# A change to a kernel

A Trainium2 kernel in Tile. Each change is traced through the code before it is run; then its result is given, and at the end why.

## The inputs

From the reference program:

~~~python
kernel_name = 'mk_cond_resid_d1_seqx_r2_bb4d94'
~~~

The reference program's inputs, by name, type and shape:

~~~text
x: float32 [64, 128, 512]
fside_16xSxS_0: float32 [16, 128, 128]
cond_64: float32 [64, 64]
mask_BxS_bk0: bool [64, 128]
L0_cond_g_in: float32 [512]
L0_cond_null_attn_bias: float32 [16]
L0_cond_Wq: float32 [512, 1024]
L0_cond_Wkv: float32 [512, 128]
L0_cond_Wo: float32 [1024, 512]
L0_cond_g_out: float32 [512]
~~~

## The kernel

This version passes the check below. Parts that the changes do not touch are left out, as marked.

~~~python
from contextlib import ExitStack
import concourse.bass as bass
import concourse.tile as tile
from concourse import mybir
from concourse.masks import make_identity
from concourse._compat import with_exitstack
FP = mybir.dt.float32
U8 = mybir.dt.uint8
AF = mybir.ActivationFunctionType
ALU = mybir.AluOpType
AX = mybir.AxisListType
PSUM = bass.MemoryType.PSUM
@with_exitstack
def kernel_body(
    ctx: ExitStack,
    tc: tile.TileContext,
    x: bass.AP,
    attn_bias: bass.AP,
    cond: bass.AP,
    mask: bass.AP,
    g_in: bass.AP,
    null_bias: bass.AP,
# ... lines 23 to 27 left out
):
    nc = tc.nc
    B, N, DIM = x.shape
    H = attn_bias.shape[0]
    DH = w_kv.shape[1] // 2
    P = 128
    KC = DIM // P
    NC = H // 2
    HC = NC // 2
    GB = 4
    NG = B // GB
    TOK = GB * N
    KVN = 2 * DH
    Q = 32
    NQ = P // Q
    NF = NC // 2
    R8 = 2 * NF
    NL = DH
    ROW = 1 + NL + N + 1
    LK, UK = slice(1, 1 + NL), slice(1 + NL, 1 + NL + N)
    assert NQ == GB and NQ == KC
    EPS = 1e-5
    NEG = -1.0e38
    XB = 3
    assert N == P and DH == 64 and TOK == 512
    ctx.enter_context(tc.manual_schedule())
    const = ctx.enter_context(tc.tile_pool(name="const", bufs=1))
    ps_s = ctx.enter_context(tc.tile_pool(name="ps_s", bufs=1, space=PSUM))
    ps_q = ctx.enter_context(tc.tile_pool(name="ps_q", bufs=1, space=PSUM))
    ps_y = ctx.enter_context(tc.tile_pool(name="ps_y", bufs=1, space=PSUM))
    ps_w = ctx.enter_context(tc.tile_pool(name="ps_w", bufs=2, space=PSUM))
    xp = ctx.enter_context(tc.tile_pool(name="xp", bufs=XB))
    rp = ctx.enter_context(tc.tile_pool(name="rp", bufs=2))
    xs, res, m8s = {}, {}, {}
    def load_x(m):
# ... lines 63 to 70 left out
        xs[m] = pool.tile([P, DIM], FP, tag=tag, name=f"x_{m}", **kw)
# ... lines 72 to 78 left out
    def load_res(b):
        if b == B - 1:
            res[b] = hp.tile([P, DIM], FP, tag="y", name=f"res_{b}", bufs=3)
        else:
            pool, tag = (xp, "x") if b >= B - 4 else (rp, "res")
            res[b] = pool.tile([P, DIM], FP, tag=tag, name=f"res_{b}")
        nc.sync.dma_start(out=res[b], in_=x[b])
    gp = ctx.enter_context(tc.tile_pool(name="gp", bufs=2))
    def load_mask(g):
        m8s[g] = gp.tile([P, TOK], U8, tag="m8", name=f"m8_{g}")
        nc.sync.dma_start(
            out=m8s[g],
            in_=mask[g * GB : (g + 1) * GB].rearrange("b n -> (b n)").partition_broadcast(P),
        )
    wq = const.tile([P, KC, H * DH], FP, name="wq")
    gin = const.tile([P, KC], FP, name="gin")
    gin8 = const.tile([P, KC], FP, name="gin8")
    wkv = const.tile([P, KC, KVN], FP, name="wkv")
    nkv = const.tile([P, 1], FP, name="nkv")
    nbp = const.tile([P, R8], FP, name="nbp")
    nv2 = const.tile([P, 1], FP, name="nv2")
    nbh = const.tile([P, H], FP, name="nbh")
    biasp = const.tile([P, R8, ROW], FP, name="biasp")
    later = const.tile([P, ROW], FP, name="later")
    wo = const.tile([P, NC, DIM], FP, name="wo")
    gob = const.tile([P, DIM], FP, name="gob")
    wq_r = w_q.rearrange("(kc p) f -> p kc f", p=P)
    half = slice(0, NF * P), slice(NF * P, NC * P)
    def load_wq(eng, kc, h):
        eng.dma_start(out=wq[:, kc, half[h]], in_=wq_r[:, kc, half[h]])
# ... lines 109 to 122 left out
    def load_second():
        for m in range(XB + 1, 2 * GB):
            load_x(m)
        nc.sync.dma_start(
            out=nkv, in_=cond[0:2].rearrange("r d -> (r d)").unsqueeze(1)
        )
        nc.sync.dma_start(out=nbh, in_=null_bias.partition_broadcast(P))
        load_mask(0)
        for i in range(2):
            load_bias(i)
        load_mask(1)
    def load_null_value():
        for r in range(2):
            nc.sync.dma_start(
                out=nv2[r * DH : (r + 1) * DH, :], in_=cond[1].unsqueeze(1)
            )
    def quad(s):
        return slice(s * Q, (s + 1) * Q)
    def load_bias(i):
        bias_r = attn_bias.rearrange("(u f r) i j -> u r i f j", u=2, r=2)
        for u in range(2):
            rows = quad(2 * i + u)
            for r in range(2):
                rf = slice(r * NF, (r + 1) * NF)
                nc.sync.dma_start(
                    out=biasp[rows, rf, LK], in_=bias_r[u, r, quad(i), :, 0:NL]
                )
                nc.sync.dma_start(
                    out=biasp[rows, rf, UK], in_=bias_r[u, r, quad(NQ - 1 - i)]
                )
# ... lines 153 to 165 left out
    def null_columns():
        for s in range(NQ):
            u = s % 2
            nc.vector.tensor_copy(
                nbp[quad(s)].rearrange("p (r f) -> p r f", r=2),
                nbh[quad(s), u * R8 : (u + 1) * R8].rearrange("p (f r) -> p r f", r=2),
            )
    def null_shift(lo, hi):
        for k in range(lo, hi):
            row = biasp[:, k, 1 : ROW - 1]
            nc.vector.scalar_tensor_tensor(
                row, row, nbp[:, k : k + 1], later[:, 1 : ROW - 1], ALU.subtract, ALU.add
            )
    def load_late():
        nc.sync.dma_start(out=wo, in_=w_o.rearrange("(c p) e -> p c e", p=P))
        nc.sync.dma_start(out=gob, in_=g_out.partition_broadcast(P))
    sp = ctx.enter_context(tc.tile_pool(name="sp", bufs=2))
    bp = ctx.enter_context(tc.tile_pool(name="bp", bufs=2))
    hp = ctx.enter_context(tc.tile_pool(name="hp", bufs=2))
    small = ctx.enter_context(tc.tile_pool(name="small", bufs=4))
    ident = bp.tile([P, P], FP, tag="kept", name="ident", bufs=1)
    make_identity(nc, ident)
    nhalf = const.tile([P, 1], FP, name="nhalf")
# ... lines 189 to 191 left out
    warm = const.tile([P, 1], FP, name="warm")
    nc.scalar.activation(warm, nhalf, AF.Exp)
    mneg = const.tile([P, GB, ROW], FP, name="mneg")
    nc.gpsimd.memset(mneg[:, :, 0 : ROW : ROW - 1], 0.0)
    dp = ctx.enter_context(tc.tile_pool(name="dp", bufs=2, space=bass.MemoryType.DRAM))
    xT, qT, kT, vr = {}, {}, {}, {}
    stats = {}
    def norm_stats(m, power=True):
        st = small.tile([P, 6], FP, tag="st", name=f"st_{m}")
        nc.vector.bn_stats(st, xs[m])
        mv = small.tile([P, 2], FP, tag="mv", name=f"mv_{m}")
        nc.vector.bn_aggr(mv, st)
        rstd = small.tile([P, 1], FP, tag="rstd", name=f"rstd_{m}")
        nc.vector.tensor_scalar(rstd, mv[:, 1:2], EPS, None, ALU.add)
        stats[m] = mv, rstd
        if power:
            norm_pow(m)
    def norm_pow(m):
        rstd = stats[m][1]
        nc.gpsimd.tensor_tensor(rstd, rstd, nhalf, ALU.pow)
    xnmr = {}
    def norm_nmr(m):
        mv, rstd = stats[m]
        nmr = small.tile([P, 1], FP, tag="nmr", name=f"nmr_{m}")
        nc.vector.tensor_scalar(nmr, mv[:, 0:1], rstd, -1.0, ALU.mult, ALU.mult)
        xnmr[m] = nmr
    def norm_apply(m):
        if m >= GB and m not in xnmr:
            norm_nmr(m)
        mv, rstd = stats.pop(m)
        xm = xs[m]
        if m < GB:
            nc.vector.tensor_scalar(
                xm, xm, mv[:, 0:1], rstd, ALU.subtract, ALU.mult
            )
        else:
            nc.scalar.activation(
                xm, xm, AF.Identity, bias=xnmr.pop(m), scale=rstd
            )
    xbs = {}
    def tokens_T(m):
        g, t = divmod(m, GB)
        if g not in xbs:
            xbs[g] = hp.tile([P, NQ, KC, NQ, Q], FP, tag="xb", name=f"xb_{g}", bufs=1)
        nc.vector.transpose(
            xbs[g][:, :, :, t, :].rearrange("p j c q -> p c j q"),
            xs.pop(m).rearrange("p (c j k) -> p c j k", c=KC, k=Q),
        )
    xds = {}
    def tokens_out(g):
        xds[g] = dp.tile([P, NQ, KC * NQ * Q], FP, tag="xd", name=f"xd_{g}")
        nc.sync.dma_start(
            out=xds[g], in_=xbs.pop(g).rearrange("p j c t q -> p j (c t q)")
        )
    def tokens_in(g):
        xT[g] = gp.tile([P, GB, KC, N], FP, tag="xT", name=f"xT_{g}")
        xd = xds.pop(g).rearrange("(i p) j e -> j p i e", p=Q)
        for j in range(NQ):
            nc.sync.dma_start(
                out=xT[g][j * Q : (j + 1) * Q].rearrange("p i c n -> p i (c n)"),
                in_=xd[j],
            )
    def kv_mm(m):
        g, t = divmod(m, GB)
        pkv = ps_w.tile([P, 2 * N], FP, tag="w", name=f"pkv_{m}")
        for kc in range(KC):
            nc.tensor.matmul(
                pkv,
                wkv[:, kc, :],
                xT[g][:, t : t + 2, kc, :],
                start=(kc == 0),
                stop=(kc == KC - 1),
            )
        return pkv
    vts, vds = {}, {}
    def kv_out(m, pkv):
        g, t = divmod(m, GB)
        if t == 0:
            kT[g] = hp.tile([P, NQ, GB, Q], FP, tag="kT", name=f"kT_{g}")
        nc.vector.tensor_scalar(
            kT[g][:, :, t : t + 2, :],
            pkv.rearrange("p (t i q) -> p i t q", t=2, q=Q),
            nkv,
            None,
            ALU.subtract,
        )
    vtile = {}
    def values_T(g):
        vtile[g] = hp.tile([P, NQ, GB, Q], FP, tag="vt", name=f"vt_{g}", bufs=1)
        nc.vector.transpose(vtile[g][DH:], kT[g][DH:])
    def values_send(g):
        if g not in vtile:
            values_T(g)
        vt = vtile.pop(g)
        vds[g] = dp.tile([Q, NQ, GB, 2, Q], FP, tag="vd", name=f"vd_{g}")
        for c in range(2):
            nc.sync.dma_start(
                out=vds[g][:, :, :, c, :], in_=vt[DH + c * Q : DH + (c + 1) * Q]
            )
    def keys_send(g):
        nc.sync.dma_start(out=kT[g][DH:], in_=kT[g][:DH])
    def values_fetch(g):
        vr[g] = hp.tile([P, NQ, GB, DH], FP, tag="vr", name=f"vr_{g}", bufs=1)
        vd = vds.pop(g).rearrange("p j t c d -> p (j t c d)")
        for s in range(NQ):
            nc.sync.dma_start(
                out=vr[g][quad(s)].rearrange("p j t d -> p (j t d)"), in_=vd
            )
    HK, HT, HF = KC // 2, TOK // 2, H * DH // 2
    lo_k, hi_k = slice(0, HK), slice(HK, KC)
    lo_t, hi_t = slice(0, HT), slice(HT, TOK)
    wS = const.tile([P, 3, HK, HF], FP, name="wS")
# ... lines 304 to 308 left out
    GH, FH = GB // 2, NF // 2
    def q_tile(g, fp):
        for h in range(2):
            slot = 2 * fp + h if g % 2 == 0 else fp + 2 * h
            qT[g, fp, h] = gp.tile(
                [P, FH, GH, NQ, 2, Q], FP, tag=f"q{slot}", name=f"qT_{g}_{fp}_{h}", bufs=1
            )
    def q_part(g, c, h):
        f = c % NF
        if (g, f // FH, h) not in qT:
            q_tile(g, f // FH)
        return qT[g, f // FH, h][:, f % FH, :, :, c // NF, :]
    def weight_sum(k):
        o, p, m, op = {
            1: (s1, a21, a22, ALU.add),
            2: (s2, s1, a11, ALU.subtract),
            4: (s4, a12, s2, ALU.subtract),
            3: (s3, a11, a21, ALU.subtract),
        }[k]
        nc.vector.tensor_tensor(o, p, m, op)
    def token_sum(g, k):
        xS[g, k] = gp.tile([P, GB // 2, HK, N], FP, tag=f"xS{k}", name=f"xS{k}_{g}", bufs=1)
        lo, hi = xT[g][:, 0 : GB // 2], xT[g][:, GB // 2 :]
        b11, b12 = lo[:, :, lo_k], hi[:, :, lo_k]
        b21, b22 = lo[:, :, hi_k], hi[:, :, hi_k]
        p, m = {
            1: (b12, b11),
            2: (b22, xS.get((g, 1))),
            3: (b22, b12),
            4: (b21, xS.get((g, 2))),
        }[k]
        nc.gpsimd.tensor_tensor(xS[g, k], p, m, ALU.subtract)
    LEAF = 2
    LEAVES = 2, 4, 3, 1, 5
    wL = const.tile([P, len(LEAVES), 3, FH, P], FP, name="wL")
    xL, xL15, leaves = {}, {}, {}
    def by_block(tag):
        return prod[tag].rearrange("p (t i q) -> p t i q", t=2, i=NQ)
    def leaf_blocks(k):
        w = {1: a11, 2: a12, 3: s4, 4: a22, 5: s1}[k].rearrange("p k (f r m) -> p k r f m", r=2, m=P)
        return w[:, 0, 0], w[:, 1, 0], w[:, 0, 1], w[:, 1, 1]
    def leaf_weights(k, j, on=nc.gpsimd):
        w11, w12, w21, w22 = leaf_blocks(k)
        t1, t2, t4 = (wL[:, LEAVES.index(k), i] for i in range(3))
        o, p, m, op = {
            1: (t1, w21, w22, ALU.add),
            2: (t2, t1, w11, ALU.subtract),
            4: (t4, w12, t2, ALU.subtract),
            3: (w21, w11, w21, ALU.subtract),
        }[j]
        on.tensor_tensor(o, p, m, op)
    def leaf_tokens(g, k):
        b = {
            1: lambda: xT[g][:, 0:GH, lo_k],
            2: lambda: xT[g][:, 0:GH, hi_k],
            3: lambda: xT[g][:, GH:, hi_k],
            4: lambda: xS[g, 4],
            5: lambda: xS[g, 1],
        }[k]()
        return b[:, 0, 0], b[:, 1, 0], b[:, 0, 1], b[:, 1, 1]
    def leaf_sums(g, k, on=nc.gpsimd):
        n = 4 if k == 3 else 3
        if k in (1, 5):
            if g not in xL15:
                xL15[g] = bp.tile([P, 2, 3, N], FP, tag="kept", name=f"xL15_{g}", bufs=1)
            xL[g, k] = xL15[g][:, k // 5]
        else:
            xL[g, k] = gp.tile([P, n, N], FP, tag=f"xL{k}", name=f"xL{k}_{g}", bufs=1)
# ... lines 377 to 381 left out
    def leaf(c, k, stage, on):
# ... lines 383 to 386 left out
        if stage == 0 and on == "T":
            leaves[k] = ps_w.tile([P, 3, N], FP, tag="w", name=f"pl{k}_{g}_{f}")
# ... lines 389 to 396 left out
        def mm(to, w, t, start=False):
            nc.tensor.matmul(to, w, t, start=start, stop=True, skip_group_check=True)
        def onto(o, p):
            nc.vector.tensor_tensor(o, p, o, ALU.add)
        def one(p):
            return p.rearrange("p (i q) -> p i q", i=NQ)
        def two(p):
            return p.rearrange("p a (i q) -> p a i q", i=NQ)
# ... lines 405 to 425 left out
    def product(g, f, k, pool, tag, start=True):
        if start:
            prod[tag] = pool.tile([P, HT], FP, tag=tag, name=f"p{tag}_{g}_{f}_{k}")
# ... lines 429 to 448 left out
    def keep(tag, name):
        if "all" not in kept:
            kept["all"] = bp.tile([P, 3, HT], FP, tag="kept", name="kept", bufs=1)
        kept[name] = kept["all"][:, ("p1", "u2", "u3").index(name)]
        nc.scalar.copy(kept[name], prod[tag])
    chain, turn = {}, {}
    def q_pair(c):
        g, f = divmod(2 * c + 4, GB)
        return g, f // FH, f
    def q_rows(g, fp, u, h):
        return qT[g, fp, h][:, :, :, :, u, :]
    def pair_block(tag):
        return chain[tag].rearrange("p f t (i q) -> p f t i q", i=NQ)
    def split(c, k, stage, on):
# ... lines 463 to 466 left out
        if stage == 0 and on == "T":
            if k == 1:
                q_tile(g, fp)
            chain[tag] = ps_q.tile([P, FH, GH, N], FP, tag=tag, name=f"p{tag}_{g}_{f}_{k}")
            turn[k] = bp.tile([P, 1 + k // 5, N], FP, tag=f"turn{k}", name=f"turn{k}_{g}_{f}", bufs=1)
# ... lines 472 to 478 left out
        def mm(to, w, t, start=False):
            nc.tensor.matmul(to, w, t, start=start, stop=True, skip_group_check=True)
        def add(o, p, m):
            nc.vector.tensor_tensor(o, p, m, ALU.add)
# ... lines 483 to 527 left out
    def pair_copy(c, k):
        g, fp, f = q_pair(c)
        nc.scalar.copy(q_rows(g, fp, k - 6, 7 - k), pair_block("a"))
    def pair_sum(c, u):
        g, fp, f = q_pair(c)
        nc.vector.tensor_tensor(
            q_rows(g, fp, u, 1), pair_block("c"), q_rows(g, fp, u, 1 - u), ALU.add
        )
    def q_out(g, c, toks, tag, name=None):
        o = q_part(g, c, toks.start // HT)
        p = prod[tag].rearrange("p (t i q) -> p t i q", t=2, i=NQ)
        if name is None:
            nc.scalar.copy(o, p)
        else:
            k = kept.pop(name).rearrange("p (t i q) -> p t i q", t=2, i=NQ)
            nc.vector.tensor_tensor(o, p, k, ALU.add)
    S, nmax, rsum = {}, {}, {}
    def mask_neg(g):
        m8 = m8s.pop(g).rearrange("p (t j) -> p t j", t=GB)
        for keys, m in ((LK, m8[:, :, 0:NL]), (UK, m8)):
            nc.vector.tensor_scalar(
                mneg[:, :, keys], m, 0.0, NEG, ALU.is_equal, ALU.mult
            )
    def bias_add(b):
        g, t = divmod(b, GB)
        pool, kw = (hp, dict(tag="xb", bufs=1)) if b == B - 2 else (gp, dict(tag="xT")) if b == B - 1 else (sp, dict(tag="s"))
        S[b] = pool.tile([P, R8, ROW], FP, name=f"s_{b}", **kw)
        nc.gpsimd.tensor_tensor(
            S[b],
            biasp,
            mneg[:, t].unsqueeze(1).broadcast_to([P, R8, ROW]),
            ALU.add,
        )
    KEYS = LK, UK
    WITH_NULL = slice(0, 1 + NL), slice(1 + NL, ROW)
# ... lines 563 to 577 left out
    def scores_upper(b, pool, tags):
        if len(tags) == 1:
            ps = pool.tile([P, 2, NF, N], FP, tag=tags, name=f"ps_{b}_1")
            heads(b, 1, [ps[:, r] for r in range(2)])
            pss[b, 1] = [(slice(0, R8), ps)]
        else:
            ps = [pool.tile([P, NF, N], FP, tag=t, name=f"ps_{b}_1{r}") for r, t in enumerate(tags)]
            heads(b, 1, ps)
            pss[b, 1] = [(slice(r * NF, (r + 1) * NF), ps[r]) for r in range(2)]
    def scores_lower(bs):
        low = [
            ps_q.tile([P, 2, NF, NL], FP, tag="ac"[r], name=f"ps_{bs[0]}_0{r}")
            for r in range(2)
        ]
        for k, b in enumerate(bs):
            heads(b, 0, [low[r][:, k] for r in range(2)])
            pss[b, 0] = [(slice(r * NF, (r + 1) * NF), low[r][:, k]) for r in range(2)]
    pss = {}
    def scores_add(b, hf):
        for ks, ps in pss.pop((b, hf)):
            sv = S[b][:, ks, KEYS[hf]]
            if ks.stop - ks.start == R8:
                sv = sv.rearrange("p (r f) j -> p r f j", r=2)
            nc.vector.tensor_tensor(sv, ps, sv, ALU.add)
    def scores_max(b, hf):
        if b not in nmax:
            nmax[b] = small.tile([P, 2, R8], FP, tag="nmax", name=f"nmax_{b}")
        nc.vector.tensor_reduce(
            nmax[b][:, hf], S[b][:, :, WITH_NULL[hf]], AX.X, ALU.max, negate=True
        )
    def exps(b, hf, lo=0, hi=R8):
        if b not in rsum:
            rsum[b] = small.tile([P, 2, R8], FP, tag="rsum", name=f"rsum_{b}")
        for k in range(lo, hi):
            row = S[b][:, k, WITH_NULL[hf]]
            nc.scalar.activation(
                row,
                row,
                AF.Exp,
                bias=nmax[b][:, hf, k : k + 1],
                accum_out=rsum[b][:, hf, k : k + 1],
            )
    def exps_half(b, hf):
        exps(b, hf)
        rinv(b, hf)
        scale(b, hf)
    rinvs = {}
    def rinv(b, hf):
        rinvs[b, hf] = small.tile([P, R8], FP, tag="rinv", name=f"rinv_{b}_{hf}")
        nc.vector.reciprocal(rinvs[b, hf], rsum[b][:, hf])
    def scale(b, hf):
        sv = S[b][:, :, KEYS[hf]]
        nc.gpsimd.tensor_tensor(
            sv,
            sv,
            rinvs.pop((b, hf)).unsqueeze(2).broadcast_to([P, R8, sv.shape[2]]),
            ALU.mult,
        )
    oT, ys = {}, {}
    sbs = {}
    def blocks_T(b):
        sb = hp.tile([P, 6, R8, Q], FP, tag="sb", name=f"sb_{b}", bufs=2)
        nc.vector.transpose(
            sb.rearrange("p j e q -> p e j q"),
            S[b][:, :, 1 : ROW - 1].rearrange("p e (j k) -> p e j k", k=Q),
        )
        sbs[b] = sb
    pos = {}
    def value_banks(n, last=False):
        def bank(pool, t):
            return pool.tile([P, 2, 2, NF, Q], FP, tag=t, name=f"po{t}_{n}")
        p0, p2 = (bank(ps_q, t) for t in "ac") if last else (bank(ps_y, t) for t in "XY")
        pS = ps_s.tile([P, 2, 2, 2, NF, Q], FP, tag="s", name=f"pos_{n}")
        return p0, pS[:, 0], p2, pS[:, 1]
    def values(bs):
        banks = value_banks(bs[0])
        for k, b in enumerate(bs):
            values_one(b, k, banks)
    def values_one(b, k, banks):
        both, upper = slice(None), slice(1, 2)
        if True:
            g, t = divmod(b, GB)
            sb = sbs.pop(b)
            po = pos[b] = [bank[:, k] for bank in banks]
            def part(s, j, half, start=False):
                slots = slice(j, 2 + j + 1, 2) if half is both else slice(2 + j, 3 + j)
                for r in range(2):
                    rows = slice(r * DH, (r + 1) * DH)
                    nc.tensor.matmul(
                        po[s][rows, half],
                        vr[g][quad(s), j, t, :],
                        sb[quad(s), slots, r * NF : (r + 1) * NF, :],
                        start=start,
                        stop=True,
                        skip_group_check=True,
                        tile_position=(s * Q, r * DH),
                    )
            for n, (i, j, half) in enumerate(
                (
                    (0, 1, upper),
                    (1, 2, upper),
                    (0, 2, upper),
                    (1, 1, both),
                    (0, 3, upper),
                    (1, 0, both),
                    (0, 0, both),
                )
            ):
                for s in (2 * i, 2 * i + 1):
                    part(s, j, half, start=n < 2)
    def values_out(b, ss, dve=False):
        if b not in oT and b < B - 2:
            oT[b] = bp.tile([P, NC, N], FP, tag="oT", name=f"oT_{b}")
        elif b not in oT:
            two = gp.tile([P, 2, NC, N], FP, tag="xT", name=f"oT_{b}")
            oT[B - 2], oT[B - 1] = two[:, 0], two[:, 1]
        for s in ss:
            i, u = divmod(s, 2)
            blocks = slice(i, NQ - i, NQ - 1 - 2 * i)
            o = oT[b][:, u * NF : (u + 1) * NF, :].rearrange(
                "p f (i q) -> p i f q", i=NQ
            )[:, blocks]
            if dve:
                nc.vector.tensor_scalar(o, pos[b][s], nv2, None, ALU.add)
            else:
                nc.scalar.activation(o, pos[b][s], AF.Identity, bias=nv2)
    HE = DIM // 2
    lo_e, hi_e = slice(0, HE), slice(HE, DIM)
    lo_c, hi_c = slice(0, HC), slice(HC, NC)
    wT = const.tile([P, 3, HC, HE], FP, name="wT")
    e11, e12 = wo[:, lo_c, lo_e], wo[:, lo_c, hi_e]
    e21, e22 = wo[:, hi_c, lo_e], wo[:, hi_c, hi_e]
    yS = {}
    def out_weight_sum(k):
        o, p, m = (
            (wT[:, 0], e12, e11),
            (wT[:, 1], e22, wT[:, 0]),
            (e12, e22, e12),
            (wT[:, 2], e21, wT[:, 1]),
        )[k]
        nc.gpsimd.tensor_tensor(o, p, m, ALU.subtract)
    def out_sum(p, k):
        if k == 0:
            yS[p] = bp.tile([P, HC, N], FP, tag="yS", name=f"yS_{p}", bufs=1)
        def part(i, cs):
            return oT[p + i][:, cs]
        o, l, m, op = (
            lambda: (yS[p], part(1, lo_c), part(1, hi_c), ALU.add),
            lambda: (part(0, lo_c), yS[p], part(0, lo_c), ALU.subtract),
            lambda: (part(1, lo_c), part(1, hi_c), part(0, lo_c), ALU.subtract),
            lambda: (part(0, hi_c), part(0, hi_c), part(0, lo_c), ALU.subtract),
        )[k]()
        nc.gpsimd.tensor_tensor(o, l, m, op)
    def out_product(p, k, pool, tag, start=True):
        key = "y" + tag
        if start:
            prod[key] = pool.tile([P, HE], FP, tag=tag, name=f"py{tag}_{p}_{k}")
        h, w = {
            1: lambda: (oT[p][:, lo_c], e11),
            2: lambda: (oT[p][:, hi_c], e21),
            3: lambda: (oT[p][:, hi_c], e22),
            4: lambda: (oT[p + 1][:, hi_c], wT[:, 2]),
            5: lambda: (yS[p], wT[:, 0]),
            6: lambda: (oT[p][:, lo_c], wT[:, 1]),
            7: lambda: (oT[p + 1][:, lo_c], e12),
        }[k]()
        for c in range(HC):
            nc.tensor.matmul(
                prod[key],
                h[:, c, :],
                w[:, c, :],
                start=(start and c == 0),
                stop=(c == HC - 1),
                skip_group_check=not start,
            )
    def out_keep(name, slot, dve):
        kept[name] = bp.tile([P, HE], FP, tag=f"ky{slot}", name=f"k{name}", bufs=1)
        copy_out(kept[name], prod["yX"], dve)
    def y_half(b, e):
        if b not in ys:
            if at_end:
                k = (b - (B - 6)) // 2
                if k not in at_end[0]:
                    at_end[0][k] = gp.tile([P, 2, DIM], FP, tag=f"q{k}", name=f"y_end_{k}", bufs=1)
                ys[b] = at_end[0][k][:, b % 2]
            else:
                ys[b] = hp.tile([P, DIM], FP, tag="y", name=f"y_{b}", bufs=3)
        return ys[b][:, lo_e if e == 0 else hi_e]
    def out_part(b, e, tag, name):
        nc.vector.tensor_tensor(y_half(b, e), prod["y" + tag], kept[name], ALU.add)
    def out_last(b):
        copy_out(y_half(b, 0), prod["yX"], False)
    at_end = []
    def copy_out(o, i, dve):
        (nc.vector.tensor_copy if dve else nc.scalar.copy)(o, i)
    yn, yns = {}, {}
    parts = {}
    def stats_part(b, e):
        if b not in parts:
            parts[b] = small.tile([P, 2, 6], FP, tag="stp", name=f"stp_{b}", bufs=2)
        nc.vector.bn_stats(parts[b][:, e], y_half(b, e))
    def pair_stats(b):
        if b in parts:
            st = parts.pop(b)
        else:
            st = small.tile([P, 6], FP, tag="st", name=f"sto_{b}")
            nc.vector.bn_stats(st, ys[b])
        mv = small.tile([P, 2], FP, tag="mvo", name=f"mvo_{b}")
        nc.vector.bn_aggr(mv, st)
        rstd = small.tile([P, 1], FP, tag="rstdo", name=f"rstdo_{b}")
        nc.vector.tensor_scalar(rstd, mv[:, 1:2], EPS, None, ALU.add)
        yn[b] = mv, rstd
    def pair_pow(b):
        nc.gpsimd.tensor_tensor(yn[b][1], yn[b][1], nhalf, ALU.pow)
    nmrs = {}
    def pair_nmr(b):
        mv, rstd = yn.pop(b)
        nmr = small.tile([P, 1], FP, tag="nmro", name=f"nmro_{b}")
        nc.vector.tensor_scalar(nmr, mv[:, 0:1], rstd, -1.0, ALU.mult, ALU.mult)
        nmrs[b] = nmr, rstd
    def pair_norm(b):
        nmr, rstd = nmrs.pop(b)
        if b // 2 not in yns:
            yns[b // 2] = ps_s.tile([P, 2, DIM], FP, tag="s", name=f"yn_{b}")
        yn[b] = yns[b // 2][:, b % 2]
        nc.scalar.activation(yn[b], ys[b], AF.Identity, bias=nmr, scale=rstd)
    gain = [gob]
    y_mid = {}
    def gain_copy():
        gain[0] = ps_q.tile([P, DIM], FP, tag="a", name="gain")
        nc.scalar.copy(gain[0], gob)
    def pair_center(b):
        mv, rstd = yn[b]
        if b < B - 6:
            o = ys[b]
        else:
            if b // 2 not in yns:
                yns[b // 2] = ps_s.tile([P, 2, DIM], FP, tag="s", name=f"yc_{b}")
            o = y_mid[b] = yns[b // 2][:, b % 2]
        nc.vector.scalar_tensor_tensor(
            o, ys[b], mv[:, 0:1], gain[0], ALU.subtract, ALU.mult
        )
    def pair_scale(b):
        mv, rstd = yn.pop(b)
        nc.vector.scalar_tensor_tensor(
            ys[b], y_mid.pop(b, ys[b]), rstd, res.pop(b), ALU.mult, ALU.add
        )
    def pair_gain(b):
        nc.vector.tensor_tensor(yn[b], yn[b], gob, ALU.mult)
    def pair_residual(b):
        nc.vector.tensor_tensor(ys[b], yn.pop(b), res.pop(b), ALU.add)
    def store(b):
        nc.sync.dma_start(out=out[b], in_=ys.pop(b))
    def weights_q(kc, h):
        w = wq[:, kc, half[h]]
        nc.vector.tensor_scalar(w, w, gin8[:, kc : kc + 1], None, ALU.mult)
    def weights_kv():
        nc.vector.tensor_tensor(
            wkv, wkv, gin.unsqueeze(2).broadcast_to([P, KC, KVN]), ALU.mult
        )
    def out_mm(p, k):
        if k in (1, 6, 7) or (k == 4 and not at_end):
            out_product(p, k, ps_y, "X", start=k == 1)
        elif k == 5 or (k == 3 and not at_end):
            out_product(p, k, ps_y, "Y", start=k == 5)
        else:
            out_product(p, k, ps_w, "w")
    def out_copy(p, k, dve=False):
        if k == 4:
            out_last(p + 1)
        else:
            out_keep({1: "yp1", 6: "yu2", 7: "yu3"}[k], 2 if k == 6 else 1, dve)
    def out_add(p, k):
        if k == 2:
            out_part(p, 0, "w", "yp1")
        elif k == 7:
            out_part(p + 1, 1, "Y", "yu3")
        else:
            out_part(p, 1, "Y", "yu2")
    def region_mm(c):
        b0, b1, n0, n1 = (2 * c + i for i in range(4))
        if n0 < B:
            scores_upper(n0, ps_s, "s")
            scores_lower((n0, n1))
            scores_upper(n1, ps_w, "ww")
        if 0 <= b0 < B:
            values((b0, b1))
    EVEN = (
        ("mask_load",),
        ("vout", 1, 2),
        ("split", 1, 0),
        ("vout", 1, 3),
        ("vout", 0, 1),
        ("stats", 0),
        ("split", 5, 0),
        ("vout", 0, 3),
        ("tsum", 4),
        ("scopy", 1, 0),
        ("vout", 1, 1),
        ("kv",),
        ("smax", 0, 0),
        ("vout", 0, 0),
        ("vout", 1, 0),
        ("pow", 0),
        ("sadd", 1, 0),
        ("scopy", 5, 0),
        ("vfetch",),
        ("smax", 0, 1),
        ("vout", 0, 2),
        ("osum", 0),
        ("exps", 0, 0, 6, 8),
        ("mneg",),
        ("split", 1, 1),
        ("out", 1),
        ("scopy", 1, 1),
        ("nmr", 0),
        ("exps", 0, 1, 2, 4),
        ("lsum", 2),
        ("sadd", 1, 1),
        ("sadd", 5, 0),
        ("exps", 0, 0, 2, 4),
        ("stats", 1),
        ("split", 1, 2),
        ("out", 5),
        ("scopy", 1, 2),
        ("kvout",),
        ("norm", 0),
        ("pow", 1),
        ("sadd", 1, 2),
        ("smax", 1, 1),
        ("lsum", 3),
        ("exps", 0, 1, 4, 6),
        ("split", 1, 3),
        ("exps", 0, 1, 6, 8),
        ("out", 2),
        ("nstats", 0),
        ("okeep", 1),
        ("osum", 1),
        ("scopy", 1, 3),
        ("smax", 1, 0),
        ("exps", 0, 1, 0, 2),
        ("gain", 0),
        ("leaf", 2, 0),
        ("split", 5, 1),
        ("npow", 0),
        ("prod", 6),
        ("ladd", 2, 0),
        ("scopy", 5, 1),
        ("oadd", 2),
        ("exps", 1, 0, 0, 2),
        ("tsum", 3),
        ("nmr", 1),
        ("nnmr", 0),
        ("rinv", 0, 1),
        ("resid", 0),
        ("napply", 0),
        ("nstats", 1),
        ("store", 0),
        ("scale", 0, 1),
        ("leaf", 2, 1),
        ("pcopy", 6),
        ("xload", 2),
        ("exps", 0, 0, 4, 6),
        ("split", 5, 2),
        ("ladd", 2, 1),
        ("leaf", 3, 0),
        ("out", 6),
        ("scopy", 5, 2),
        ("exps", 0, 0, 0, 2),
        ("sadd", 5, 2),
        ("osum", 2),
        ("norm", 1),
        ("rinv", 0, 0),
        ("ladd", 3, 0),
        ("tokT", 0),
        ("leaf", 2, 2),
        ("exps", 1, 1, 2, 4),
        ("npow", 1),
        ("gain", 1),
        ("align",),
        ("split", 5, 3),
        ("lsum", 4),
        ("okeep", 6),
        ("prod", 7),
        ("ladd", 2, 2),
        ("exps", 1, 1, 6, 8),
        ("resid", 1),
        ("exps", 1, 0, 4, 6),
        ("store", 1),
        ("scale", 0, 0),
        ("xload", 3),
        ("leaf", 2, 3),
        ("pcopy", 7),
        ("leaf", 3, 1),
        ("ladd", 2, 3),
        ("qsum", 0),
        ("exps", 1, 1, 0, 2),
        ("osum", 3),
        ("leaf", 4, 0),
        ("out", 7),
        ("qsum", 1),
        ("exps", 1, 1, 4, 6),
        ("ladd", 3, 1),
        ("res", 1),
        ("exps", 1, 0, 2, 4),
        ("ladd", 4, 0),
        ("nnmr", 1),
        ("rinv", 1, 1),
        ("blocksT", 0),
        ("leaf", 3, 2),
# ... lines 988 to 1027 left out
    ODD = (
# ... lines 1029 to 1191 left out
    def products(name, *args):
        if name == "leaf":
            return (1, 3, 2, 1)[args[1]]
        if name == "split":
            return ((4, 1, 1, 1), (3, 1, 1, 2))[args[0] // 5][args[1]]
        return {"out": 4, "kv": 4, "prod": 4}.get(name, 0)
# ... lines 1198 to 1203 left out
        def when(on, fn):
            return fn if on else lambda *a: None
# ... lines 1206 to 1258 left out
        def sends():
            if even and send < NG:
                values_send(send)
                keys_send(send)
# ... lines 1263 to 1267 left out
    def keep_busy(k):
        pb = ps_s.tile([P, P], FP, tag="s", name="busy")
        for _ in range(k):
            nc.tensor.matmul(pb, ident, ident, start=True, stop=True)
# ... lines 1272 to 1274 left out
    FRONT = (
# ... lines 1276 to 1544 left out
        ("smax", 3, 1),
        ("exps", 3, 0, 6, 8),
        ("pow", 12),
        ("vout", 0, 1),
        ("q", 1, 7, 0),
        ("exps", 2, 0, 2, 4),
        ("osum", 0, 1),
        ("out", 0, 2),
        ("qk", 1, 7, 0),
        ("ocopy", 0, 1),
        ("qo", 1, 7, 0),
        ("exps", 3, 0, 0, 2),
        ("osum", 0, 2),
        ("mneg", 1),
        ("exps", 2, 0, 0, 2),
        ("xload", 14),
        ("q", 1, 3, 0),
        ("osum", 0, 3),
        ("exps", 2, 0, 4, 6),
        ("q", 1, 4, 0),
        ("exps", 3, 1, 0, 2),
        ("qo", 1, 3, 0),
        ("rinv", 2, 0),
        ("scale", 2, 0),
        ("q", 1, 5, 1),
        ("qc", 1, 4, 0),
        ("exps", 3, 1, 6, 8),
        ("q", 1, 1, 1),
        ("lw", 5, 3),
        ("blocksT", 2),
        ("exps", 3, 0, 4, 6),
        ("tsum", 2, 1),
        ("align", 98),
        ("out", 0, 6),
        ("exps", 3, 1, 2, 4),
        ("qk", 1, 1, 1),
        ("stats", 13),
        ("exps", 3, 1, 4, 6),
        ("lw", 1, 3),
        ("q", 1, 6, 1),
        ("bias", 4),
        ("rinv", 3, 1),
        ("out", 0, 5),
        ("qk", 1, 6, 1),
        ("ocopy", 0, 6),
        ("exps", 3, 0, 2, 4),
        ("rinv", 3, 0),
        ("q", 1, 7, 1),
        ("out", 0, 7),
        ("scale", 3, 1),
        ("qk", 1, 7, 1),
        ("qo", 1, 7, 1),
        ("oadd", 0, 2),
        ("qo", 1, 2, 1),
        ("q", 1, 3, 1),
        ("pow", 13),
        ("ocopy", 0, 7),
        ("oadd", 0, 7),
        ("scale", 3, 0),
        ("kv", 8),
        ("nmr", 13),
        ("tsum", 2, 2),
        ("blocksT", 3),
        ("out", 0, 3),
        ("lw", 3, 3),
        ("bias", 5),
        ("out", 0, 4),
        ("oadd", 0, 3),
        ("kvc", 8),
        ("qo", 1, 3, 1),
        ("nmr", 12),
        ("apply", 12),
        ("q", 1, 4, 1),
        ("lw", 4, 3),
        ("qc", 1, 4, 1),
        ("ocopy", 0, 4),
        ("region", 1),
        ("apply", 13),
        ("lsum", 2, 1),
        ("addS", 4, 1),
        ("addS", 5, 0),
        ("lsum", 2, 5),
        ("addS", 4, 0),
        ("tokT", 13),
        ("addS", 5, 1),
        ("tokT", 12),
        ("xload", 15),
        ("res", 1),
        ("res", 0),
    )
    TAIL = (
        ("res", 61),
        ("res", 60),
        ("smax", 60, 0),
        ("lower", 62, 63),
        ("vout", 58, 3),
        ("vfetch", 15),
        ("voutV", 59, 0),
        ("vout", 58, 1),
        ("upper", 62, "ww"),
        ("voutV", 58, 2),
        ("exps", 60, 0, 2, 4),
        ("bias", 63),
        ("voutV", 59, 1),
        ("exps", 60, 0, 0, 2),
        ("voutV", 58, 0),
        ("smax", 60, 1),
        ("res", 63),
        ("exps", 60, 0, 4, 6),
        ("out", 58, 1),
        ("res", 58),
        ("exps", 60, 0, 6, 8),
        ("res", 59),
        ("voutV", 59, 3),
        ("voutV", 59, 2),
        ("exps", 60, 1, 4, 6),
        ("addS", 62, 1),
        ("upper", 63, "s"),
        ("osum", 58, 0),
        ("exps", 60, 1, 0, 2),
        ("exps", 60, 1, 6, 8),
        ("ocopyV", 58, 1),
        ("out", 58, 2),
        ("rinv", 60, 0),
        ("smax", 61, 0),
        ("osum", 58, 1),
        ("exps", 60, 1, 2, 4),
        ("smax", 61, 1),
        ("exps", 61, 0, 6, 8),
        ("scale", 60, 0),
        ("out", 58, 5),
        ("smax", 62, 1),
        ("exps", 61, 0, 0, 2),
        ("osum", 58, 3),
        ("exps", 61, 0, 2, 4),
        ("addS", 62, 0),
        ("exps", 61, 0, 4, 6),
        ("out", 58, 6),
        ("rinv", 60, 1),
        ("osum", 58, 2),
        ("addS", 63, 0),
        ("exps", 62, 1, 2, 4),
        ("oadd", 58, 2),
        ("exps", 61, 1, 0, 2),
        ("rinv", 61, 0),
        ("addS", 63, 1),
        ("scale", 60, 1),
        ("out", 58, 3),
        ("exps", 61, 1, 2, 4),
        ("ocopyV", 58, 6),
        ("exps", 61, 1, 6, 8),
        ("smax", 62, 0),
        ("out", 58, 7),
        ("scale", 61, 0),
        ("blocksT", 60),
        ("exps", 61, 1, 4, 6),
        ("exps", 62, 0, 6, 8),
        ("exps", 62, 1, 4, 5),
        ("rinv", 61, 1),
        ("oadd", 58, 3),
        ("exps", 62, 1, 7, 8),
        ("value", 60, 0, 60),
        ("scale", 61, 1),
        ("ocopyV", 58, 7),
        ("exps", 62, 1, 5, 7),
        ("oadd3", 58, 3),
        ("pstats", 57),
        ("exps", 62, 1, 0, 2),
        ("out", 58, 4),
        ("vout", 60, 2),
        ("rinv", 62, 1),
        ("oadd", 58, 7),
        ("vout", 60, 0),
        ("scale", 62, 1),
        ("blocksT", 61),
        ("vout", 60, 1),
        ("exps", 62, 0, 0, 2),
        ("out", 60, 1),
        ("vout", 60, 3),
        ("exps", 62, 0, 4, 6),
        ("smax", 63, 1),
        ("exps", 62, 0, 2, 4),
        ("value", 61, 1, 60),
        ("olast", 58, 4),
        ("exps", 63, 1, 6, 8),
        ("rinv", 62, 0),
        ("smax", 63, 0),
        ("scale", 62, 0),
        ("vout", 61, 2),
        ("out", 60, 2),
        ("voutV", 61, 3),
        ("vout", 61, 0),
        ("voutV", 61, 1),
        ("exps", 63, 1, 4, 6),
        ("blocksT", 62),
        ("osum", 60, 0),
        ("exps", 63, 1, 2, 4),
        ("out", 60, 4),
        ("exps", 63, 1, 0, 2),
        ("osum", 60, 1),
        ("center", 57),
        ("exps", 63, 0, 4, 6),
        ("rinv", 63, 1),
        ("pstats", 56),
        ("value", 62, 0, 62),
        ("ocopy", 60, 1),
        ("scale", 63, 1),
        ("exps", 63, 0, 2, 4),
        ("center", 56),
        ("exps", 63, 0, 0, 2),
        ("out", 60, 6),
        ("voutV", 62, 2),
        ("exps", 63, 0, 6, 8),
        ("pstats", 59),
        ("osum", 60, 2),
        ("rinv", 63, 0),
        ("voutV", 62, 0),
        ("out", 60, 5),
        ("scale", 63, 0),
        ("ocopy", 60, 6),
        ("pstats", 58),
        ("vout", 62, 1),
        ("vout", 62, 3),
        ("ppow", 56),
        ("blocksT", 63),
        ("osum", 60, 3),
        ("out", 60, 7),
        ("ppow", 59),
        ("oadd", 60, 2),
        ("oadd", 60, 3),
        ("ppow", 57),
        ("value", 63, 1, 62),
        ("ocopyV", 60, 7),
        ("ppow", 58),
        ("pscale", 56),
        ("oadd", 60, 7),
        ("out", 62, 1),
        ("olast", 60, 4),
        ("vout", 63, 3),
        ("pscale", 57),
        ("vout", 63, 0),
        ("vout", 63, 2),
        ("pstats", 61),
        ("vout", 63, 1),
        ("gain",),
        ("out", 60, 3),
        ("osum", 62, 0),
        ("ocopy", 62, 1),
        ("center", 58),
        ("center", 59),
        ("osum", 62, 1),
        ("out", 62, 2),
        ("oadd3", 60, 3),
        ("pscale", 58),
        ("osum", 62, 2),
        ("pscale", 59),
        ("store", 58),
        ("out", 62, 6),
        ("res", 62),
        ("pstats", 60),
        ("osum", 62, 3),
        ("store", 59),
        ("center", 61),
        ("out", 62, 5),
        ("ppow", 61),
        ("oadd", 62, 2),
        ("ocopy", 62, 6),
        ("ppow", 60),
        ("pscale", 61),
        ("center", 60),
        ("out", 62, 3),
        ("oadd", 62, 3),
        ("pscale", 60),
        ("store", 60),
        ("out", 62, 7),
        ("oadd3", 62, 3),
        ("store", 61),
        ("part", 62, 0),
        ("part", 62, 1),
        ("pstats", 62),
        ("center", 62),
        ("out", 62, 4),
        ("ppow", 62),
        ("ocopy", 62, 7),
        ("oadd", 62, 7),
        ("pscale", 62),
        ("part", 63, 1),
        ("store", 62),
        ("olast", 62, 4),
        ("store", 57),
        ("part", 63, 0),
        ("store", 56),
        ("pstats", 63),
        ("center", 63),
        ("ppow", 63),
        ("pscale", 63),
        ("store", 63),
    )
    pq, pk, pt = {}, {}, {}
    banks = {}
    def q_half_mm(c, h):
        tag = "XY"[c % 2] if h else "ac"[c % 2]
        pq[c, h] = (ps_y if h else ps_q).tile([P, HT], FP, tag=tag, name=f"pq_{c}_{h}")
        two = slice(2 * h, 2 * h + 2)
        for kc in (2, 0, 3, 1):
            nc.tensor.matmul(
                pq[c, h],
                wq[:, kc, c * P : (c + 1) * P],
                xT[0][:, two, kc, :],
                start=(kc == 2),
                stop=(kc == 1),
            )
    def q_half_out(c, h):
        nc.scalar.copy(
            q_part(0, c, h),
            pq[c, h].rearrange("p (t i q) -> p t i q", t=2, i=NQ),
        )
    def q_mm(c, k, h):
        g, f = divmod(2 * c + 4 + h, GB)
        pool, tag = (ps_w, "w") if k == 2 else (ps_q, "c") if k in (3, 5) else (ps_q, "a")
        product(g, f, k, pool, tag, start=k in (1, 2, 5))
        if k == 2:
            pt[c, h] = prod["w"]
    def q_keep(c, k, h):
        keep("a", {1: "p1", 6: "u2", 7: "u3"}[k])
    def q_add(c, k, h):
        g, f = divmod(2 * c + 4 + h, GB)
        if k == 2:
            prod["w"] = pt.pop((c, h))
            q_out(g, f, lo_t, "w", "p1")
        else:
            q_out(g, f + HC * (k == 7), hi_t, "c", {7: "u3", 3: "u2"}[k])
    def q_copy(c, k, h):
        g, f = divmod(2 * c + 4 + h, GB)
        q_out(g, HC + f, lo_t, "a")
    def kv_step(m):
        pk[m] = kv_mm(m)
    def tokens_transpose(m):
        g, t = divmod(m, GB)
        if g not in xT:
            xT[g] = gp.tile([P, GB, KC, N], FP, tag="xT", name=f"xT_{g}")
        xh = xs.pop(m)
        pt[m] = ps_w.tile([P, KC, P], FP, tag="w", name=f"pxT_{m}")
        for kc in range(KC):
            nc.tensor.transpose(pt[m][:, kc, :], xh[:, kc * P : (kc + 1) * P], ident)
    def tokens_copy(m):
        g, t = divmod(m, GB)
        nc.scalar.copy(xT[g][:, t], pt.pop(m))
    def out_last_mm(p, k):
        out_mm(p, k)
        if k in (2, 3, 4):
            pt["y", p, k] = prod["yw"]
    def out_last_add(p, k):
        if k in (2, 3, 4):
            prod["yw"] = pt.pop(("y", p, k))
        if k == 4:
            out_part(p + 1, 0, "w", "yu3")
        elif k == 3:
            o = y_half(p, 1)
            nc.vector.tensor_tensor(o, prod["yw"], o, ALU.add)
        else:
            out_add(p, k)
    def value_step(b, k, n):
        if n not in banks:
            banks[n] = value_banks(n, True)
        values_one(b, k, banks[n])
    def out_step(p, k):
        (out_last_mm if at_end else out_mm)(p, k)
    act = {
        "stats": lambda m: norm_stats(m, False),
        "pow": norm_pow,
        "nmr": norm_nmr,
        "apply": norm_apply,
        "xTt": tokens_transpose,
        "xTc": tokens_copy,
        "tokT": tokens_T,
        "tok_out": tokens_out,
        "tok_in": tokens_in,
        "wq": weights_q,
        "wkv": weights_kv,
        "wsum": weight_sum,
        "lw": leaf_weights,
        "ows": out_weight_sum,
        "tsum": token_sum,
        "lsum": leaf_sums,
        "busy": keep_busy,
        "causal": causal,
        "nullc": null_columns,
        "nulls": null_shift,
        "mneg": mask_neg,
        "bias": bias_add,
        "qh": q_half_mm,
        "qhc": q_half_out,
        "q": q_mm,
        "qk": q_keep,
        "qo": q_add,
        "qc": q_copy,
        "kv": kv_step,
        "kvc": lambda m: kv_out(m, pk.pop(m)),
        "vT": values_T,
        "vsend": values_send,
        "ksend": keys_send,
        "vfetch": values_fetch,
        "region": region_mm,
        "lower": lambda *bs: scores_lower(bs),
        "upper": lambda b, tags: scores_upper(b, ps_s if tags == "s" else ps_w, tags),
        "addS": scores_add,
        "smax": scores_max,
        "exps": exps,
        "rinv": rinv,
        "scale": scale,
        "blocksT": blocks_T,
        "value": value_step,
        "vout": lambda b, s: values_out(b, (s,)),
        "voutV": lambda b, s: values_out(b, (s,), True),
        "osum": out_sum,
        "out": out_step,
        "ocopy": lambda p, k: out_copy(p, k),
        "ocopyV": lambda p, k: out_copy(p, k, True),
        "oadd": lambda p, k: (out_add if not at_end or k == 7 or (k == 3) else out_last_add)(p, k),
        "oadd3": out_last_add,
        "olast": out_last_add,
        "part": stats_part,
        "pstats": pair_stats,
        "ppow": pair_pow,
        "center": pair_center,
        "pscale": pair_scale,
        "gain": gain_copy,
        "xload": load_x,
        "mask": load_mask,
        "late": load_late,
        "nullv": load_null_value,
        "res": load_res,
        "store": store,
        "align": lambda offset: nc.tensor.addr_align(256, offset=offset, max_nops=16),
    }
    for name, *args in FRONT:
        act[name](*args)
    for c in range(LEAF, B // 2 - 2):
        cycle(c)
    at_end.append({})
    for name, *args in TAIL:
        act[name](*args)
_INS = [
    "x",
    "fside_16xSxS_0",
    "cond_64",
    "mask_BxS_bk0",
    "L0_cond_g_in",
    "L0_cond_null_attn_bias",
    "L0_cond_Wq",
# ... lines 1996 to 1999 left out
_OUTS = [((64, 128, 512), "float32")]
def kernel(**inputs):
# ... lines 2002 to 2008 left out
    for name in _INS:
        a = _np.ascontiguousarray(inputs[name])
        arrays[f"in_{name}_dram"] = a
        args.append(nc.dram_tensor(f"in_{name}_dram", a.shape, _mybir.dt.from_np(a.dtype), kind="ExternalInput").ap())
    for i, (shape, dtype) in enumerate(_OUTS):
        dt = _mybir.dt.from_np(_np.dtype(dtype))
        args.append(nc.dram_tensor(f"out_{i}_dram", shape, dt, kind="ExternalOutput").ap())
# ... lines 2016 to 2021 left out
~~~

## The check

Each version is built for the chip and then run in the instruction-level simulator with its race detector on. The run must end, and the outputs must be finite and agree with the reference within bounds. A version can fail by a data race, a semaphore race, a deadlock, NaN or inf, wrong values, a read of memory that it has not written, or a refusal by the build. The simulator fills memory that was never written with NaN and refuses most reads of bytes that still belong to an earlier tile. Tile gives a tile its slot at its first write; tiles of one tag take their slots in the order in which the code first writes them, while other ready work may be reordered; a deadlock over slots is found when the kernel is built.

## Change 1, to the kernel above

~~~diff
--- before.py
+++ after.py
@@ -782,9 +782,9 @@
         else:
             st = small.tile([P, 6], FP, tag="st", name=f"sto_{b}")
             nc.vector.bn_stats(st, ys[b])
-        mv = small.tile([P, 2], FP, tag="mvo", name=f"mvo_{b}")
+        mv = small.tile([P, 2], FP, tag="mvo", name=f"mvo_{b}", bufs=6)
         nc.vector.bn_aggr(mv, st)
-        rstd = small.tile([P, 1], FP, tag="rstdo", name=f"rstdo_{b}")
+        rstd = small.tile([P, 1], FP, tag="rstdo", name=f"rstdo_{b}", bufs=6)
         nc.vector.tensor_scalar(rstd, mv[:, 1:2], EPS, None, ALU.add)
         yn[b] = mv, rstd
     def pair_pow(b):
@@ -1742,7 +1742,6 @@
         ("out", 60, 4),
         ("exps", 63, 1, 0, 2),
         ("osum", 60, 1),
-        ("center", 57),
         ("exps", 63, 0, 4, 6),
         ("rinv", 63, 1),
         ("pstats", 56),
@@ -1750,15 +1749,14 @@
         ("ocopy", 60, 1),
         ("scale", 63, 1),
         ("exps", 63, 0, 2, 4),
-        ("center", 56),
         ("exps", 63, 0, 0, 2),
         ("out", 60, 6),
-        ("voutV", 62, 2),
+        ("vout", 62, 2),
         ("exps", 63, 0, 6, 8),
         ("pstats", 59),
         ("osum", 60, 2),
         ("rinv", 63, 0),
-        ("voutV", 62, 0),
+        ("vout", 62, 0),
         ("out", 60, 5),
         ("scale", 63, 0),
         ("ocopy", 60, 6),
@@ -1774,19 +1772,21 @@
         ("oadd", 60, 3),
         ("ppow", 57),
         ("value", 63, 1, 62),
-        ("ocopyV", 60, 7),
+        ("ocopy", 60, 7),
         ("ppow", 58),
-        ("pscale", 56),
         ("oadd", 60, 7),
         ("out", 62, 1),
         ("olast", 60, 4),
         ("vout", 63, 3),
-        ("pscale", 57),
         ("vout", 63, 0),
         ("vout", 63, 2),
         ("pstats", 61),
         ("vout", 63, 1),
         ("gain",),
+        ("center", 57),
+        ("center", 56),
+        ("pscale", 56),
+        ("pscale", 57),
         ("out", 60, 3),
         ("osum", 62, 0),
         ("ocopy", 62, 1),
~~~

### Trace

1. Diff, in order.
 - `pair_stats`: tags `mvo` and `rstdo` of pool `small` go from 4 slots to 6.
 - `("center", 57)` and `("center", 56)` leave their early places.
 - `voutV` 62,2 and 62,0 become `vout`, so ScalarE reads `pos[62][2]` and `pos[62][0]` and writes `oT[62]`.
 - `ocopyV` 60,7 becomes `ocopy`: ScalarE copies `prod["yX"]` into tag `ky1`.
 - `pscale` 56 and 57 leave; both centers and both scales now follow `("gain",)`.

2. Names. `pair_center` reads `gain[0]`. It was `gob`; now `gain_copy` has run, so it is `ps_q.tile([P, DIM])`, written by `nc.scalar.copy(gain[0], gob)` with equal values. For 56 and 57, `b < B - 6` (58) holds, so `o = ys[b]`. The inputs are `ys[b]` in SBUF, the pointer `mv[:, 0:1]` in SBUF, and one PSUM tensor. The Trainium skill's PSUM page allows VectorE one PSUM tensor input and does not count pointer scalars. The output is SBUF fp32, 512 columns fill one bank, so the operands are legal.

3. Does the gain tile overwrite value banks? Tag `a` was held by `value_banks(62)`, p0, which is `pos[62][0]` and `pos[63][0]`. Its readers are `vout` 62,0 and `vout` 63,0, both traced before `gain`. The copy sits on ScalarE behind them and carries the slot release. No later entry takes `ps_q`.

4. Live statistics tiles. First writes: 57, 56, 59, 58, 61, 60, 62, 63. At `pstats` 61, tiles 57, 56, 59, 58 all await `pscale`, so 61 is the fifth. Four slots would stall VectorE in front of its own `pscale`; six hold five. At `pstats` 60, 56 to 59 have been scaled and 61 is live. Tag `st` is freed by each `bn_aggr`, so its four slots suffice. Each cycle call uses the same line, so the count is consistent.

5. Does the later `pscale` starve `res`? `rp` has two slots, held by 56 and 57; `res` 58 and 59 wait on the sync queue for `pscale` 56 and 57. Entries issuing DMAs after `("res", 59)` begin with `store` 58, which comes after both scales. Nothing VectorE needs before `pscale` 56 is behind those loads. `pscale` 58 needs `res` 58, and it follows `pscale` 56. There is no cycle.

6. Slots of `ys`. y_56 and y_57 lie in `y` (three slots) with `res_63`, which reuses a tile older than 56. Rows from 58 on use `q{k}`. Stores of 57 and 56 remain near the end, after the scales.

7. The `ps_s` tag `s`: `center` 58 takes it after all `vout` 62 and 63. Centers 56 and 57 do not touch it.

8. `vout` 62 on ScalarE. `value` 62 precedes it. oT_62 uses the last `xT` slot, whose xT_15 readers precede TAIL's value work. `osum` 62 comes after all eight reads. `value` 63 writes these banks in the other `k` half; Tile orders same-bank accesses within a tensor. Bias `nv2` is written early.

9. `ocopy` 60,7. `out` 60,7 precedes it; `ky1` was last read by `oadd` 60,2, also earlier. `oadd` 60,7 follows, and `out` 62,1 takes `X` afterward. ScalarE order of the `vout` 62 and `ocopy` entries is vout 62,2, vout 62,0, ocopy 60,6, vout 62,1 and 62,3, ocopy 60,7; each waits only on earlier entries.

10. Space, with H=16 and 32-byte padding: const 87200, xp 6144, rp 4096, gp 47104, sp 12416, bp 16896, hp 36864 give 210720. `small` was 1664, so 212384; four extra 32-byte slots make 212512. Against about 212,800, about 300 bytes are left. Lines of `leaf`, `split` and the constants are left out; a hidden 512-byte tile would matter, but the printed tiles fit.

11. Waits removed: centers 56 and 57 formerly ran without waiting for ScalarE's gain copy. That copy waits on `vout` 63, fed by `value` 63 and `blocksT` 63, all ahead on VectorE and PE. That closes.

12. Weighing: no wrong name, slot cycle or unordered pair appears. The riskiest new access is `center` 57 reading PSUM `gain`, closed by `gain_copy` being traced just before it. The tight SBUF total is the remaining risk. The forecast is a pass.

Verdict before the run: it passes the check (chance of passing: 85 in 100).

### Result

The version passed the check.

## Why change 1 passed

A near version deadlocked:

~~~text
DeadlockException: Deadlock detected!
Tile res_58_13477 (needed by I-13478, InstDMACopy from kernel.py::85) is waiting for a slot of tag 'res' of pool 'rp' (bufs=2); all of that tag's slots are held by res_56_13387, res_57_13385.
Tile mvo_61_13869 (needed by I-13870, InstBNStatsAggregate from kernel.py::786) is waiting for a slot of tag 'mvo' of pool 'small' (bufs=4); all of that tag's slots are held by mvo_56_13737, mvo_57_13634, mvo_58_13807, mvo_59_13789.
Tile pyw_62_3_13932 (needed by I-13933, InstMatmult from kernel.py::745) is waiting for a slot of tag 'w' of pool 'ps_w' (bufs=2); all of that tag's slots are held by pyw_60_3_13876, pyw_62_2_13893.
[cut]
~~~

From that version to this one:

~~~diff
--- before.py
+++ after.py
@@ -783,7 +783,7 @@
             st = small.tile([P, 6], FP, tag="st", name=f"sto_{b}")
             nc.vector.bn_stats(st, ys[b])
-        mv = small.tile([P, 2], FP, tag="mvo", name=f"mvo_{b}")
+        mv = small.tile([P, 2], FP, tag="mvo", name=f"mvo_{b}", bufs=6)
         nc.vector.bn_aggr(mv, st)
-        rstd = small.tile([P, 1], FP, tag="rstdo", name=f"rstdo_{b}")
+        rstd = small.tile([P, 1], FP, tag="rstdo", name=f"rstdo_{b}", bufs=6)
         nc.vector.tensor_scalar(rstd, mv[:, 1:2], EPS, None, ALU.add)
         yn[b] = mv, rstd
@@ -1784,4 +1784,8 @@
         ("vout", 63, 1),
         ("gain",),
+        ("center", 57),
+        ("center", 56),
+        ("pscale", 56),
+        ("pscale", 57),
         ("out", 60, 3),
         ("osum", 62, 0),
@@ -1789,8 +1793,4 @@
         ("center", 58),
         ("center", 59),
-        ("center", 57),
-        ("center", 56),
-        ("pscale", 56),
-        ("pscale", 57),
         ("osum", 62, 1),
         ("out", 62, 2),
~~~

The change moves `("center", 57)`, `("center", 56)` and both scales behind `("pstats", 61)`. In `pair_stats` each pair needs an `mvo` tile, last read by `center`, and an `rstdo` tile, last read by `pscale`. The code first writes these tiles in the order 57, 56, 59, 58, 61. At `pstats` 61 the first four are still live, so it needs a fifth slot. `bufs=6` on both tags supplies it, and the peak is five, because 56 to 59 are scaled before `pstats` 60.

The near version left the pool's `bufs=4`. Its message shows `mvo_61` waiting while `mvo_56`, `mvo_57`, `mvo_58` and `mvo_59` hold every slot. Their releases are centers that stand later in the hand-ordered VectorE stream. The other two waits follow. `res_58` needs `rp` slots that `pscale` 56 and 57 free, and `pyw_62_3` needs a `w` slot such as that of `pyw_60_3`, read by the later `oadd3` 60,3. The rule comes from the message and the code: no instruction may need a slot whose release lies behind it on its own engine.

In the kernel before the change, four slots sufficed because both centers and both scales preceded `pstats` 61. The reordering of the centers after `gain` still leaves them behind `pstats` 61, so it likely does not cure the deadlock; either hunk alone was not run.

On a chip. No chip run of this version is shown, and a pass in the simulator leaves that open.

The trace in hindsight. The forecast was right. Step 4 decided it: five live tiles against six slots, and a stall with four, which the near version's message confirms for `mvo`. Step 5's dependence of `res` 58 on the scales of 56 and 57 also appears there. The count in step 10 recomputes to 212512 of about 212,800 bytes, and the build's acceptance settles its doubt about a hidden tile. Steps 4, 8 and 10 rested partly on left-out lines: the cycle's uses of the tags, the earlier `xT` holders, and unprinted tiles.

To carry over. When the last readers of per-item tiles are moved later in a hand-ordered stream, count the tiles live at each later first write of that tag on the same engine, and check that the count does not exceed `bufs`.
